# A change to a kernel

A Trainium2 kernel in raw Bass. Each change is traced through the code before it is run; then its result is given, and at the end why.

## The inputs

The reference program's inputs, by name, type and shape:

~~~text
x: float32 [16, 256, 256]
ctx_1024: float32 [16, 256, 256]
mask_BxS2_bk1: bool [16, 256]
L0_attn_A: float32 [64, 64]
L0_attn_Bm: float32 [256, 64]
L0_attn_W_imp: float32 [256, 64]
L0_attn_W_router: float32 [64, 256]
L0_attn_compress: float32 [64, 256, 128]
L0_attn_K: float32 [8192, 128]
L0_attn_V: float32 [8192, 256]
L0_xattn_Wq: float32 [256, 1024]
L0_xattn_Wkv: float32 [256, 2048]
L0_xattn_Wo: float32 [1024, 256]
L0_xattn_bo: float32 [256]
L0_ffn_controller: float32 [256, 32, 4]
L0_ffn_f1: float32 [256, 32, 4, 32]
L0_ffn_bias: float32 [32, 4, 32]
L0_ffn_f2: float32 [32, 4, 32, 256]
~~~

## The kernel

This version passes the check below. Parts that the changes do not touch are left out, as marked.

~~~python
from contextlib import ExitStack
import numpy as np
import concourse.bass as bass
from concourse import mybir
F32 = mybir.dt.float32
F32R = mybir.dt.float32r
U32 = mybir.dt.uint32
U8 = mybir.dt.uint8
ALU = mybir.AluOpType
ACT = mybir.ActivationFunctionType
AX = mybir.AxisListType.X
P = 128
B, S, D = 16, 256, 256
KT = D // P
TT = S // P
SD = 64
NC = 64
R = 128
NK = 8192
TOPK = 8
KW = 1024
H, DH = 16, 64
INNER = H * DH
NP = H // 2
GT = 32
SLOTS = 128
F = 32
NG = B * S // GT
NT = B * S // P
NQ = SLOTS // 4
RAD = 16
EPS = 1e-5
K_SCALE = float(R) ** -0.5
A_SCALE = float(DH) ** -0.5
E_LO, E_HI = float(np.exp(np.float32(-5.0))), float(np.exp(np.float32(5.0)))
PRE_PE = {k: n + 1 for n, k in enumerate(("scan1", "scan2", "hproj", "imp_pe", "impT_pe", "nw_pe", "nwT_pe"))}
PRE_DVE = {k: n + 1 for n, k in enumerate(("scan1_evac", "scan2_evac", "hm_evac", "imp_max", "imp_sm", "uw_done",
                                           "nw_done", "nd_done"))}
NG_SC = 8
CB = 512
CH = 2048
NCH = NK // CH
PER = CH // CB
SCORES = NK // CB
NEX = 10
U = 4
NX = 6
NF = 9
NI = 3
AHEAD = 12
def turn_jobs(c):
    cross, mid, prep, out = (0 <= c + n < B for n in (0, 1, 3, -1))
    jobs = []
    if c > 0 and cross:
        jobs += [("K", c, j) for j in range(4)]
    if out:
        jobs += [("WO", c - 1, t) for t in range(TT)]
    if cross:
        jobs += [("Q", c, j) for j in range(4)]
    if prep:
        jobs += [("q", c + 3, 0)]
    if cross:
        jobs += [("PV", c, j) for j in range(NP // 2)]
    if c == -1:
        jobs += [("K", 0, j) for j in range(4)]
    if mid:
        jobs += [("V", c + 1, j) for j in range(4)]
    return jobs
JOB = {key: n for n, key in enumerate(key for c in range(-3, B + 1) for key in turn_jobs(c))}
def build(nc, x, xT, xTs, ctxT, mcol, A, AT, BmT, WimpT, WrT, comp, KmT, V, Wq, Wk, Wv, Wo, bo, ctrl, f1, fb, f2,
          ident, eye2, tie, cidx, out):
    rsc = nc.dram_tensor("den_scratch", [4, 2, 4, S], F32, kind="Internal").ap()
    scd = nc.dram_tensor("shared_compress", [B * KT, P * R], F32, kind="Internal").ap()
    x2d = nc.dram_tensor("x2_scratch", [B * S, D], F32, kind="Internal").ap()
    with ExitStack() as ctx:
        names = {}
        def sem(name):
            if name not in names:
                names[name] = ctx.enter_context(nc.semaphore(name))
            return names[name]
        def sb(stack, name, shape, dt=F32):
            return stack.enter_context(nc.sbuf_tensor(name, shape, dt))
        def ps(name, cols):
            return ctx.enter_context(nc.psum_tensor(name, [P, cols], F32))
# ... lines 85 to 101 left out
        kl = sb(main, "keysT_lo", [P, NK], F32R)
        wh, wl = sb(main, "wqkv_hi", [P, 3, KT, INNER], F32R), sb(main, "wqkv_lo", [P, 3, KT, INNER], F32R)
        wo = sb(main, "wo", [P, NP, D])
        bob = sb(main, "bo_bcast", [P, D])
# ... lines 106 to 169 left out
        x1l = sb(work, "x1T_lo", [P, KT, S], F32R)
        ct = sb(work, "ctxT_in", [P, KT, S])
        cth, ctl = sb(work, "ctx_hi", [P, KT, S], F32R), sb(work, "ctx_lo", [P, KT, S], F32R)
        kt = sb(work, "kT", [P, NP, S])
        qt = sb(work, "qT_heads", [P, NP, S])
        vv = sb(work, "v", [P, KT, INNER])
        ex = [sb(work, f"exp{i}", [P, KT, S]) for i in range(NEX)]
        main.close()
# ... lines 178 to 212 left out
        def need(eng, name, v):
            if v > 0:
                eng.wait_ge(sem(name), v)
        def job_bank(key):
            return pp[JOB[key] % 2]
        def job_free(eng, key):
            need(eng, f"proj_free{JOB[key] % 2}", JOB[key] // 2)
        def job_full(eng, key):
            need(eng, f"proj_full{JOB[key] % 2}", JOB[key] // 2 + 1)
        def job_done(eng, key):
            need(eng, f"proj_free{JOB[key] % 2}", JOB[key] // 2 + 1)
        def full(key):
            return sem(f"proj_full{JOB[key] % 2}")
        def free(key):
            return sem(f"proj_free{JOB[key] % 2}")
        def score_block(c, e):
            n = 2 * SCORES * c + 3 * SCORES + AHEAD + e
            return n, n // (2 * SCORES), n // SCORES % TT, n % SCORES
        TURNS = range(-4, B + 1)
        def hidden_done(eng, q):
            need(eng, ("hidden_act", "hidden_dve")[q % 2], q // 2 + 1)
        def unit_done(eng, u):
            need(eng, ("ffn2_act", "ffn2_dve")[u % 2], u // 2 + 1)
        rt_bank = [sp_[0], sp_[1], bank4[:, 0, :], bank4[:, 2, :]]
        tr_bank = [bank4[:, 1, :], bank4[:, 3, :], sp_[0], sp_[1]]
        WCHUNKS = [(w, n, k) for n, w in ((2, Wv), (1, Wk), (0, Wq)) for k in range(KT)]
        @block.sync
        def _(sp):
            sp.dma_start(pw[:, 1, :], A).then_inc(sem("A_in"), 16)
            sp.dma_start(tpw[0][:, :], AT).then_inc(sem("A_in"), 16)
            sp.dma_start(bmt[:, :], BmT).then_inc(sem("bmt_in"), 16)
            for q in range(4):
                h, bs = q // 2, slice(q % 2 * 8, q % 2 * 8 + 8)
                sp.dma_start(xs[:, :, h, bs, :], xTs[:, :, h, bs, :]).then_inc(sem(f"xs_in{q}"), 16)
            for g in range(NG_SC):
# ... lines 248 to 256 left out
            sp.dma_start(sct[:, :, :], scd_v[0]).then_inc(sem("sct_in"), 16)
            for n, (w, i, k) in enumerate(WCHUNKS):
                sp.dma_start(wraw[:, 1, i, k, :], w[:, k * INNER:(k + 1) * INNER]).then_inc(sem(f"w_in{n}"), 16)
            sp.dma_start(wo[:, :, :], Wo).then_inc(sem("wo_in"), 16)
            sp.wait_ge(sem("main_ready"), 1)
            for c in TURNS:
                m, a, p = c + 1, c + 2, c - 1
                if 0 <= m < B:
                    need(sp, "ctx_lo", m)
                    sp.dma_start(ct[:, :, :], ctxT[:, :, m * S:(m + 1) * S]).then_inc(sem("ct_in"), 16)
                if 0 <= p < B:
                    need(sp, "x2_done", p + 1)
# ... lines 269 to 277 left out
                for h in range(2):
                    n = 2 * c + h
                    if 0 <= c < B:
# ... lines 281 to 284 left out
                        for o in range(2):
                            sp.dma_start(kt[64 * o:64 * o + 64, 4 * h:4 * h + 4, :],
                                         rsc[n % 4, o].unsqueeze(0).to_broadcast([64, 4, S])).then_inc(sem(f"rb_in{h}"), 16)
                    if h == 0 and 0 <= a < B:
                        need(sp, "x1_done", TT * a)
                        sp.dma_start(acc[:, 1, :], xn_v[a, 1]).then_inc(sem("xn_in1"), 16)
            sp.wait_ge(sem("x2_stored"), 16 * B)
            def pair_load(n):
                sp.dma_start(xb[n % NX][:, :, :], x2_t[n % B]).then_inc(sem(f"xb_in{n % NX}"), 16)
# ... lines 294 to 302 left out
            for n in range(NT):
                need(sp, "out_done", n + 1)
                sp.dma_start(out_t[n], oo[n % U][:, :]).then_inc(sem(f"out_stored{n % U}"), 16)
                if n % 2 == 1 and n // 2 + NX < B:
                    need(sp, "sum3", n + 1)
                    pair_load(B + n // 2 + NX)
# ... lines 309 to 311 left out
        def _(pe):
            def mm(o, l, r, start=True, stop=True):
                return nc.tensor.matmul(o, l, r, start=start, stop=stop, skip_group_check=True)
            def mm3(o, lh, ll, rh, rl, first, last):
                mm(o, lh, rh, start=first, stop=False)
                mm(o, lh, rl, start=False, stop=False)
                return mm(o, ll, rh, start=False, stop=last)
            def warm(n):
                for _ in range(n):
                    mm(pp[0][:, 0:P], hm[:, 0, 0:4, :].rearrange("p b m -> p (b m)"),
                       hm[:, 1, 0:4, :].rearrange("p b m -> p (b m)"))
            def power(r):
                if r:
                    pe.wait_ge(sem("pow_evac"), r)
                src, n = (pw, 1 << r) if r < 4 else (qw, 1 << (r - 4))
                m = 7 if r == 7 else n
                last = mm(scp[r % 2][:, 0:m * SD], tpw[r][:, :],
                          src[0:SD, 1:1 + m, :].rearrange("p a b -> p (a b)"))
                if r < 7:
                    last = mm(scp[r % 2][0:SD, 512:512 + 2 * SD], src[0:SD, n, :], tpw[r][:, :])
                last.then_inc(sem("pow_pe"), 1)
            def bm_powers(hf):
                for k in range(KT):
                    r = slice(k * SD, (k + 1) * SD)
                    last = mm((sp_, pp)[hf][k][:, :], bmt[r, :], pw[r, 8 * hf:8 * hf + 8, :].rearrange("p a b -> p (a b)"))
                last.then_inc(sem("ba_pe"), 1)
            def router(n):
                h, b0 = n // 2, n % 2 * 8
                for k in range(KT):
                    for o in range(2):
                        last = mm(rt_bank[n][o * NC:(o + 1) * NC, :], wrt[:, k, :], xs[:, k, h, b0 + o:b0 + 8:2, :],
                                  start=(k == 0), stop=(k == KT - 1))
                last.then_inc(sem("router_pe"), 1)
            def router_transpose(n):
                pe.wait_ge(sem("router_evac"), n + 1)
                for i in range(4):
                    last = nc.tensor.transpose(tr_bank[n][:, i * P:(i + 1) * P], rtT[:, n, i * P:(i + 1) * P], idn[:, :])
                last.then_inc(sem("routerT_pe"), 1)
# ... lines 350 to 391 left out
            for j in range(4):
                for k in range(KT):
                    for c in range(4):
                        b = 4 * c + j
                        last = mm(pp[0][32 * c:32 * c + 32, 0:S], hm[:, k, b, :], xs[:, k, :, b, :],
                                  start=(j == 0 and k == 0), stop=(j == 3 and k == KT - 1))
            last.then_inc(sem("pre_pe"), 1)
            router_transpose(3)
# ... lines 400 to 404 left out
            for t in range(TT):
                for b in range(B):
                    last = mm(pp[0][0:B, 0:NC], uwd[:, t, b * B:(b + 1) * B], rte[:, t * B + b, :],
                              start=(t == 0 and b == 0), stop=(t == TT - 1 and b == B - 1))
            last.then_inc(sem("pre_pe"), 1)
            pe.wait_ge(sem("pre_dve"), PRE_DVE["nw_done"])
# ... lines 411 to 425 left out
            pe.wait_ge(sem("main_ready"), 1)
            def score(c, e):
                n, batch, tile, r = score_block(c, e)
                if not 0 <= batch < B:
                    return
                if tile == 0 and r == 0:
                    job_done(pe, ("q", batch, 0))
                need(pe, "score_evac", n - 2)
                kc, tc = slice(r * CB, (r + 1) * CB), slice(tile * P, (tile + 1) * P)
                hi, lo = qth[batch % 2][:, tc], qtl[batch % 2][:, tc]
                mm3(scb[n % 3], hi, lo, kh[:, kc], kl[:, kc], True, True).then_inc(sem("score_full"), 1)
            def project(key, weight, cols, rh, rl):
                job_free(pe, key)
                for o in range(2):
                    cs = slice(cols + o * P, cols + (o + 1) * P)
                    for k in range(KT):
                        last = mm3(job_bank(key)[:, o * S:(o + 1) * S], wh[:, weight, k, cs], wl[:, weight, k, cs],
                                   rh[:, k, :], rl[:, k, :], k == 0, k == KT - 1)
                last.then_inc(full(key), 1)
            def x1_transpose(batch, tile):
                need(pe, "x1_done", TT * batch + tile + 1)
                need(pe, "exp_done", H * batch + tile - 1)
                for k in range(KT):
                    last = nc.tensor.transpose(sp_[tile][:, k * P:(k + 1) * P],
                                               x1[batch % 2][:, tile, k * P:(k + 1) * P], idn[:, :])
                last.then_inc(sem("x1T_pe"), 1)
            def sims(c, p):
                if p % 2 == 0:
                    job_done(pe, ("K", c, p // 2))
                    job_done(pe, ("Q", c, p // 2))
                need(pe, "exp_done", H * c + 2 * p)
                for k in range(KT):
                    for o in range(2):
                        r = slice(64 * o, 64 * o + 64)
                        last = mm(sp_[o][:, k * S:(k + 1) * S], kt[r, p, k * P:(k + 1) * P], qt[r, p, :])
                last.then_inc(sem("sim_full"), 1)
            def values(c, j):
                key = ("PV", c, j)
                if j == 0:
                    for i in range(4):
                        job_done(pe, ("V", c, i))
                job_free(pe, key)
                for p in (2 * j, 2 * j + 1):
                    need(pe, "clip_done", H * c + 2 * p + 2)
                    for k in range(KT):
                        for o in range(2):
                            h = 2 * p + o
                            last = mm(job_bank(key)[64 * o:64 * o + 64, (p % 2) * S:(p % 2 + 1) * S],
                                      vv[:, k, h * DH:(h + 1) * DH], ex[(H * c + h) % NEX][:, k, :],
                                      start=(k == 0), stop=(k == KT - 1))
                last.then_inc(full(key), 1)
            def denominators(c, h):
                need(pe, "rden_done", 2 * c + h)
                for j in range(2):
                    for k in range(KT):
                        for q in range(4):
                            last = mm(den[32 * q:32 * q + 32, :], sel[:, j, :],
                                      ex[(H * c + 8 * h + 4 * j + q) % NEX][:, k, :],
                                      start=(j == 0 and k == 0), stop=(j == 1 and k == KT - 1))
                last.then_inc(sem("den_full"), 1)
            def shared_q(batch):
                key = ("q", batch, 0)
                need(pe, "xt_in", 16 * (batch + 1))
                need(pe, "sct_in", 16 * (batch + 1))
                job_free(pe, key)
                for k in range(KT):
                    last = mm(job_bank(key)[:, 0:S], sct[:, k, :], xt[:, k, :], k == 0, k == KT - 1)
                last.then_inc(full(key), 1)
            for c in TURNS:
                m, a, p = c + 1, c + 2, c - 1
                cross, mid, prep, out = (0 <= b < B for b in (c, m, a + 1, p))
                if cross:
                    need(pe, "ctx_lo", c + 1)
                for j in range(4):
                    if cross and c > 0:
                        project(("K", c, j), 1, 2 * j * P, cth, ctl)
                    score(c, j)
                for tile in range(TT):
                    if out:
                        key = ("WO", p, tile)
                        need(pe, "wo_in", 16)
                        need(pe, "ot_done", 2 * (p + 1))
                        job_free(pe, key)
                        for n in range(NP):
                            last = mm(job_bank(key)[:, 0:D], qt[:, n, tile * P:(tile + 1) * P], wo[:, n, :],
                                      start=(n == 0), stop=(n == NP - 1))
                        last.then_inc(full(key), 1)
                    score(c, 4 + 2 * tile)
                    score(c, 5 + 2 * tile)
                if cross:
                    need(pe, "x1_lo", TT * (c + 1))
                for j in range(4):
                    if cross and j == 3:
                        sims(c, 0)
                    if cross:
                        project(("Q", c, j), 0, 2 * j * P, x1h, x1l)
                    score(c, 8 + j)
                if prep:
                    shared_q(a + 1)
                for j in range(NP // 2):
                    if cross and j:
                        sims(c, 2 * j)
                        values(c, j - 1)
                        if j == 2:
                            denominators(c, 0)
                    if cross:
                        sims(c, 2 * j + 1)
                    for e in range(4):
                        score(c, 12 + 4 * j + e)
                    if c == -1 and j == 1:
                        need(pe, "ctx_lo", 1)
                        need(pe, "w_lo", len(WCHUNKS))
                        project(("K", 0, 0), 1, 0, cth, ctl)
                        project(("K", 0, 1), 1, 2 * P, cth, ctl)
                    if c == -1 and j == 2:
                        project(("K", 0, 2), 1, 4 * P, cth, ctl)
                        project(("K", 0, 3), 1, 6 * P, cth, ctl)
                if cross:
                    values(c, NP // 2 - 1)
                    denominators(c, 1)
                if mid:
                    need(pe, "ctx_lo", m + 1)
                    need(pe, "w_lo", len(WCHUNKS))
                for j in range(4):
                    if mid:
                        key, tile, hf = ("V", m, j), j // 2, j % 2
                        job_free(pe, key)
                        for k in range(KT):
                            tc, cs = slice(tile * P, (tile + 1) * P), slice(hf * 512, (hf + 1) * 512)
                            last = mm3(job_bank(key)[:, :], cth[:, k, tc], ctl[:, k, tc], wh[:, 2, k, cs],
                                       wl[:, 2, k, cs], k == 0, k == KT - 1)
                        last.then_inc(full(key), 1)
                    score(c, 28 + j)
                if mid:
                    x1_transpose(m, 0)
                    x1_transpose(m, 1)
            def x2_transpose(j):
                need(pe, "x2T_evac", j - 1)
                need(pe, f"xb_in{j % NX}", 16 * (j // NX + 1))
                for t in range(2):
                    for k in range(KT):
                        last = nc.tensor.transpose(sp_[j % 2][:, (2 * k + t) * P:(2 * k + t + 1) * P],
                                                   xb[j % NX][:, t, k * P:(k + 1) * P], idn[:, :])
                last.then_inc(sem("x2T_pe"), 1)
            def logit(j):
                need(pe, "ctr_in", 16)
                need(pe, "x2T_evac", j + 1)
                need(pe, "logits", j)
                for k in range(KT):
                    last = mm(pp[0][:, 0:2 * P], ctr[:, k, :], xbt[j % 2][:, k, :, :].rearrange("p t s -> p (t s)"),
                              k == 0, k == KT - 1)
                last.then_inc(sem("logit_pe"), 1)
            def perm_transpose(j):
                need(pe, "perm_done", j + 1)
                need(pe, "perm_evac", j)
                for t in range(2):
                    last = nc.tensor.transpose(pp[1][:, t * P:(t + 1) * P], pma[:, (2 * j + t) * P:(2 * j + t + 1) * P],
                                               idn[:, :])
                last.then_inc(sem("perm_pe"), 1)
            def dispatch(j):
# ... lines 586 to 588 left out
                for t in range(2):
                    for k in range(KT):
                        c0 = (2 * t + k) * P
                        for g in range(4):
                            r = slice(GT * g, GT * (g + 1))
                            last = mm(bank4[:, g, c0:c0 + SLOTS], xb[j % NX][r, t, k * P:(k + 1) * P],
                                      pt[j % 2][r, t, :])
                last.then_inc(sem("disp_pe"), 1)
            def expert_in(q):
# ... lines 598 to 601 left out
                for k in range(KT):
                    for s in range(4):
                        r = slice(F * s, F * (s + 1))
                        last = mm(pp[q % 2][r, 0:NG], f1q[j % NF][:, k, i * P + F * s:i * P + F * (s + 1)], dtt[:, k, :, 4 * q + s, :], k == 0, k == KT - 1)
                last.then_inc(sem("ffn1_pe"), 1)
            def expert_out(j):
# ... lines 608 to 613 left out
                for i in range(2):
                    for k in range(KT):
                        for s in range(4):
                            r = slice(F * s, F * (s + 1))
                            c0 = s % 2 * CB + (2 * i + k) * NG
                            last = mm(set2[(2 * j + s // 2) % 3][:, c0:c0 + NG], f2q[j % NF][r, i, k * P:(k + 1) * P],
                                      hb[(2 * j + i) % 4][r, :])
                last.then_inc(sem("ffn2_pe"), 1)
            def inter_transpose(n):
                need(pe, "inter_evac", n - 2)
                for g in range(4):
                    for k in range(KT):
                        c0 = g * D + k * P
                        last = nc.tensor.transpose(set2[n % 3][:, c0:c0 + P], dtt[:, k, 2 * n + g // 2, :, g % 2], idn[:, :])
                last.then_inc(sem("inter_pe"), 1)
            def collect(n):
                need(pe, "inter_evac", n + 1)
                need(pe, "sum3", n - 1)
                for g in range(4):
                    t0 = n * P + GT * g
                    last = mm(pp[n % 2][GT * g:GT * (g + 1), 0:D], pma[:, t0:t0 + GT], it_[n % NI][:, g, :])
                last.then_inc(sem("comb_pe"), 1)
# ... lines 636 to 661 left out
        def _(act):
# ... lines 663 to 665 left out
            def key_hi(n):
                act.wait_ge(sem(f"k_in{n}"), 16)
                nc.scalar.copy(kh[:, n * KW:(n + 1) * KW], kraw[:, n * KW:(n + 1) * KW]).then_inc(sem("k_hi"), 1)
            def router_exp(n):
                act.wait_ge(sem("router_sub"), n + 1)
                nc.scalar.activation(rte[:, 8 * n:8 * n + 8, :], rte[:, 8 * n:8 * n + 8, :], ACT.Exp)\
                    .then_inc(sem("router_exp"), 1)
            def router_out(n):
                act.wait_ge(sem("router_pe"), n + 1)
                nc.scalar.copy(rtT[:, n, :], rt_bank[n]).then_inc(sem("router_evac"), 1)
            for hf in range(2):
                act.wait_ge(sem("ba_pe"), hf + 1)
                for k in range(KT):
                    nc.scalar.copy(ba[:, k, 8 * hf:8 * hf + 8, :].rearrange("p a b -> p (a b)"), (sp_, pp)[hf][k][:, :])\
                        .then_inc(sem("ba_evac"), 1)
            router_out(0)
# ... lines 682 to 700 left out
            for g in range(0, NG_SC, 2):
                act.wait_ge(sem("sc_pe"), g + 1)
                nc.scalar.copy(scs[:, g * 512:(g + 1) * 512], bank4[:, g % 4, :]).then_inc(sem("sc_act"), 1)
            act.wait_ge(sem("main_ready"), 1)
            def weight_hi(n):
                w, i, k = WCHUNKS[n]
                act.wait_ge(sem(f"w_in{n}"), 16)
                nc.scalar.copy(wh[:, i, k, :], wraw[:, 1, i, k, :]).then_inc(sem("w_hi"), 1)
            def weights8(batch, tile):
                need(act, "idx_done", TT * batch + tile + 1)
                nc.scalar.activation(w8[:, tile, :], v8[:, tile, :], ACT.Exp, bias=nb[:, tile:tile + 1], scale=K_SCALE,
                                     accum_out=wsum[:, tile, 0:1]).then_inc(sem("w8_exp"), 1)
            def score_out(c, e):
                n, batch, tile, r = score_block(c, e)
                if not 0 <= batch < B:
                    return
                need(act, "score_full", n + 1)
                if n % PER == 0:
                    need(act, "cand_done", n // PER - 1)
                i = n % PER
                nc.scalar.copy(srow[n // PER % 2][:, i * CB:(i + 1) * CB], scb[n % 3]).then_inc(sem("score_evac"), 1)
            def x1_hi(batch, tile):
                need(act, "x1T_pe", TT * batch + tile + 1)
                nc.scalar.copy(x1h[:, :, tile * P:(tile + 1) * P],
                               sp_[tile][:, 0:D].rearrange("p (k s) -> p k s", k=KT)).then_inc(sem("x1_hi"), 1)
            def exps(c, p):
                need(act, "sim_full", NP * c + p + 1)
                for o in range(2):
                    i = H * c + 2 * p + o
                    need(act, "den_full", (i - NEX) // 8 + 1)
                    nc.scalar.activation(ex[i % NEX][:, :, :].rearrange("p k s -> p (k s)"), sp_[o][:, :],
                                         ACT.Exp, scale=A_SCALE).then_inc(sem("exp_done"), 1)
            def heads_out(key, to):
                job_full(act, key)
                nc.scalar.copy(to, job_bank(key)[:, :]).then_inc(free(key), 1)
            for c in TURNS:
                m, a = c + 1, c + 2
                cross, mid, prep = (0 <= b < B for b in (c, m, a + 1))
                for j in range(4):
                    if cross and c > 0:
                        need(act, "ot_done", 2 * (c - 1) + 1 + j // 2)
                        heads_out(("K", c, j), kt[:, 2 * j:2 * j + 2, :].rearrange("p a s -> p (a s)"))
                    score_out(c, j)
                for e in range(4, 8):
                    score_out(c, e)
                for j in range(4):
                    if cross and j == 3:
                        exps(c, 0)
                    if cross:
                        heads_out(("Q", c, j), qt[:, 2 * j:2 * j + 2, :].rearrange("p a s -> p (a s)"))
                    score_out(c, 8 + j)
                    if mid and j == 1:
                        weights8(m, 1)
                if prep:
                    key = ("q", a + 1, 0)
                    job_full(act, key)
                    nc.scalar.copy(qth[(a + 1) % 2][:, :], job_bank(key)[:, 0:S]).then_inc(sem("q_hi"), 1)
                for j in range(NP // 2):
                    if cross and j:
                        exps(c, 2 * j)
                        heads_out(("PV", c, j - 1), qt[:, 2 * j - 2:2 * j, :].rearrange("p a s -> p (a s)"))
                    if cross:
                        exps(c, 2 * j + 1)
                    for e in range(4):
                        score_out(c, 12 + 4 * j + e)
                    if c == -2 and j < 3:
                        weight_hi(2 * j)
                        weight_hi(2 * j + 1)
                    if mid and j == 0:
                        need(act, "ct_in", 16 * (m + 1))
                        nc.scalar.copy(cth[:, :, :], ct[:, :, :]).then_inc(sem("ctx_hi"), 1)
                    if c == -1 and 1 <= j <= 2:
                        for i in (2 * j - 2, 2 * j - 1):
                            heads_out(("K", 0, i), kt[:, 2 * i:2 * i + 2, :].rearrange("p a s -> p (a s)"))
                if cross:
                    heads_out(("PV", c, NP // 2 - 1), qt[:, NP - 2:NP, :].rearrange("p a s -> p (a s)"))
                for j in range(4):
                    if mid:
                        heads_out(("V", m, j), vv[:, j // 2, 512 * (j % 2):512 * (j % 2) + 512])
                    score_out(c, 28 + j)
                    if 0 <= a < B and j == 1:
                        weights8(a, 0)
                if mid:
                    x1_hi(m, 0)
                    x1_hi(m, 1)
            def x2T_out(j):
                need(act, "x2T_pe", j + 1)
                need(act, "logit_pe", j - 1)
                nc.scalar.copy(xbt[j % 2][:, :, :, :].rearrange("p k t s -> p (k t s)"), sp_[j % 2])\
                    .then_inc(sem("x2T_evac"), 1)
            def perm_out(j):
                need(act, "perm_pe", j + 1)
                need(act, "disp_pe", j - 1)
                nc.scalar.copy(pt[j % 2][:, :, :].rearrange("p t s -> p (t s)"), pp[1][:, 0:2 * P])\
                    .then_inc(sem("perm_evac"), 1)
            def disp_out(j):
                need(act, "disp_pe", j + 1)
                for t in range(2):
                    last = nc.scalar.copy(dtt[:, :, 4 * j + 2 * t + 0, :, :],
                                          bank4[:, 0:2, t * D:(t + 1) * D].rearrange("p g (k s) -> p k s g", k=KT))
                last.then_inc(sem("disp_act"), 1)
            def hidden(q):
                need(act, "ffn1_pe", q + 1)
                need(act, "ffn2_pe", q // 2 - 1)
                nc.scalar.activation(hb[q % 4][:, :], pp[q % 2][:, 0:NG], ACT.Relu, bias=fbt[:, q:q + 1])\
                    .then_inc(sem("hidden_act"), 1)
            def expert_evac(u):
                need(act, "ffn2_pe", u // 2 + 1)
                src = set2[u % 3].rearrange("p (s i k n g) -> p i k n s g", s=2, i=2, k=KT, g=2)
                for i in range(2):
                    s0 = 4 * u + 4 * i
                    last = nc.scalar.copy(dtt[:, :, :, s0:s0 + 2, :], src[:, i])
                last.then_inc(sem("ffn2_act"), 1)
            def inter_out(n):
                need(act, "inter_pe", n + 1)
                need(act, "comb_pe", n - NI + 1)
                for i in range(2):
                    last = nc.scalar.copy(it_[n % NI][:, 2 * i:2 * i + 2, :].rearrange("p g d -> p (g d)"),
                                          set2[n % 3][:, i * CB:(i + 1) * CB])
                last.then_inc(sem("inter_evac"), 1)
# ... lines 821 to 837 left out
        def _(dve):
            def after(name, ins, n):
                ins.then_inc(sem(name), 1)
                dve.wait_ge(sem(name), n)
# ... lines 842 to 845 left out
            def power(r):
                dve.wait_ge(sem("pow_pe"), r + 1)
                dst, n = (pw, 1 << r) if r < 4 else (qw, 1 << (r - 4))
                m = 7 if r == 7 else n
                last = nc.vector.tensor_copy(dst[:, n + 1:n + 1 + m, :].rearrange("p a b -> p (a b)"),
                                             scp[r % 2][:, 0:m * SD])
# ... lines 852 to 856 left out
            def router(n):
                dve.wait_ge(sem("routerT_pe"), n + 1)
                src = tr_bank[n].rearrange("p (g n) -> p g n", n=NC)
                after("router_max", nc.vector.tensor_reduce(rmx[:, 8 * n:8 * n + 8], src, AX, ALU.max), n + 1)
                nc.vector.tensor_tensor(rte[:, 8 * n:8 * n + 8, :], src,
                                        rmx[:, 8 * n:8 * n + 8].unsqueeze(2).to_broadcast([P, 8, NC]),
                                        ALU.subtract).then_inc(sem("router_sub"), 1)
            def router_sum(n):
                dve.wait_ge(sem("router_exp"), n + 1)
                nc.vector.tensor_reduce(rsm[:, 8 * n:8 * n + 8], rte[:, 8 * n:8 * n + 8, :], AX, ALU.add)\
                    .then_inc(sem("router_sum"), 1)
# ... lines 868 to 924 left out
            def own(ins):
                n_own[0] += 1
                ins.then_inc(sem("own"), 1)
                dve.wait_ge(sem("own"), n_own[0])
            def candidates(c, s):
                g = NCH * TT * c + 3 * NCH + AHEAD // PER + s
                batch, tile, i = g // (NCH * TT), g // NCH % TT, g % NCH
                if not 0 <= batch < B:
                    return
                cs = slice(8 * i, 8 * i + 8)
                need(dve, "score_evac", PER * (g + 1))
                own(nc.vector.max(cv[:, tile, cs], srow[g % 2][:, :]))
                nc.vector.max_index(ci[:, tile, cs], cv[:, tile, cs], srow[g % 2][:, :]).then_inc(sem("cand_done"), 1)
            def merge(batch, tile):
                need(dve, "cand_done", NCH * (TT * batch + tile + 1))
                own(nc.vector.max(v8[:, tile, :], cv[:, tile, :]))
                nc.vector.tensor_scalar(nb[:, tile:tile + 1], v8[:, tile, 0:1], -K_SCALE, None, ALU.mult)
                own(nc.vector.max_index(p8[:, :], v8[:, tile, :], cv[:, tile, :]))
                nc.vector.tensor_tensor(cf[:, :], ci[:, tile, :], cix[:, 0, :], ALU.add)
                own(nc.vector.tensor_tensor(eq[:, :, :], cix[:, 1, :].unsqueeze(1).to_broadcast([P, TOPK, NCH * 8]),
                                            p8[:, :].unsqueeze(2).to_broadcast([P, TOPK, NCH * 8]), ALU.is_equal))
                own(nc.vector.tensor_tensor(eq[:, :, :], eq[:, :, :],
                                            cf[:, :].unsqueeze(1).to_broadcast([P, TOPK, NCH * 8]), ALU.mult))
                with nc.allow_low_precision(reason="one index below 2^24 and zeros: exact"):
                    nc.vector.tensor_reduce(i8[:, tile, :], eq[:, :, :], AX, ALU.add).then_inc(sem("idx_done"), 1)
            def value_sum(batch, tile, ks):
                if ks[0] == 0:
                    need(dve, "w8_exp", TT * batch + tile + 1)
                    own(nc.vector.reciprocal(wsum[:, tile, 1:2], wsum[:, tile, 0:1]))
                    own(nc.vector.tensor_scalar(w8[:, tile, :], w8[:, tile, :], wsum[:, tile, 1:2], None, ALU.mult))
                    need(dve, f"xn_in{tile}", 16 * (batch + 1))
                    need(dve, "vg_in", 16 * TOPK * (TT * batch + tile + 1))
                for k in ks:
                    own(nc.vector.scalar_tensor_tensor(acc[:, tile, :], vg[:, k, :], w8[:, tile, k:k + 1],
                                                       acc[:, tile, :], ALU.mult, ALU.add))
                if ks[-1] == TOPK - 1:
                    own(nc.vector.bn_stats(st[:, tile, :], acc[:, tile, :]))
                    own(nc.vector.bn_aggr(ag[:, tile, :], st[:, tile, :]))
                    nc.vector.tensor_scalar(ve[:, tile:tile + 1], ag[:, tile, 1:2], EPS, None, ALU.add)\
                        .then_inc(sem("sum_done"), 1)
            def value_norm(batch, tile):
                need(dve, "rstd1", TT * batch + tile + 1)
                need(dve, "x2_stored", 16 * (batch - 1))
                nc.vector.tensor_scalar(x1[batch % 2][:, tile, :], acc[:, tile, :], ag[:, tile, 0:1],
                                        rs[:, tile:tile + 1], ALU.subtract, ALU.mult).then_inc(sem("x1_done"), 1)
            def x1_lo(batch, tile):
                need(dve, "x1_hi", TT * batch + tile + 1)
                need(dve, "rden_stored", 16 * 2 * batch)
                ts = slice(tile * P, (tile + 1) * P)
                nc.vector.tensor_tensor(x1l[:, :, ts], sp_[tile][:, 0:D].rearrange("p (k s) -> p k s", k=KT),
                                        x1h[:, :, ts].bitcast(F32), ALU.subtract).then_inc(sem("x1_lo"), 1)
            def den_inverse(c, h):
                n = 2 * c + h
                need(dve, "den_full", n + 1)
                need(dve, "rden_stored", 16 * n)
                nc.vector.reciprocal(rden[:, :], den).then_inc(sem("rden_done"), 1)
            def residual2(batch, tile, z):
                key = ("WO", batch, tile)
                job_full(dve, key)
                nc.vector.tensor_tensor(z[:, tile, :], job_bank(key)[:, 0:D], z[:, tile, :], ALU.add)\
                    .then_inc(free(key), 1)
            for c in TURNS:
                m, a, p = c + 1, c + 2, c - 1
                cross, mid, attn, prep, out = (0 <= b < B for b in (c, m, a, a + 1, p))
                if mid:
                    value_sum(m, 0, range(TOPK))
                candidates(c, 0)
                z = x1[p % 2]
                if out:
                    need(dve, "bo_done", p + 1)
                    residual2(p, 0, z)
                if mid:
                    merge(m, 1)
                if out:
# ... lines 999 to 1006 left out
                candidates(c, 2)
                if prep:
                    key = ("q", a + 1, 0)
                    need(dve, "q_hi", a + 2)
                    nc.vector.tensor_tensor(qtl[(a + 1) % 2][:, :], job_bank(key)[:, 0:S],
                                            qth[(a + 1) % 2][:, :].bitcast(F32), ALU.subtract).then_inc(free(key), 1)
                if out:
                    need(dve, "rstd2", p + 1)
                    for tile in range(TT):
                        last = nc.vector.tensor_scalar(z[:, tile, :], z[:, tile, :], ag2[:, tile, 0:1],
                                                       rs2[:, tile:tile + 1], ALU.subtract, ALU.mult)
                    last.then_inc(sem("x2_done"), 1)
                candidates(c, 3)
                if mid:
                    value_norm(m, 0)
                    value_sum(m, 1, range(TOPK))
                candidates(c, 4)
                if cross:
                    den_inverse(c, 0)
                if attn:
                    merge(a, 0)
                if mid:
                    value_norm(m, 1)
                candidates(c, 5)
                if cross:
                    den_inverse(c, 1)
                candidates(c, 6)
                candidates(c, 7)
                if mid:
                    x1_lo(m, 0)
                    x1_lo(m, 1)
            def perm(j):
                need(dve, "logit_pe", j + 1)
                src = pp[0][:, 0:2 * P].rearrange("p (g t) -> p g t", t=GT)
                after("logits", nc.vector.tensor_tensor(lg[:, :, :], src,
                                                        tiet[:, :].unsqueeze(1).to_broadcast([P, 8, GT]), ALU.add), j + 1)
                own(nc.vector.tensor_reduce(mx[:, :], lg[:, :, :], AX, ALU.max))
                after("perm_done", nc.vector.tensor_tensor(
                    pma[:, 2 * j * P:2 * (j + 1) * P].rearrange("p (g t) -> p g t", t=GT), lg[:, :, :],
                    mx[:, :].unsqueeze(2).to_broadcast([P, 8, GT]), ALU.is_equal), j + 1)
            def disp_out(j):
                need(dve, "disp_pe", j + 1)
                for t in range(2):
                    last = nc.vector.tensor_copy(dtt[:, :, 4 * j + 2 * t + 1, :, :],
                                                 bank4[:, 2:4, t * D:(t + 1) * D].rearrange("p g (k s) -> p k s g", k=KT))
                last.then_inc(sem("disp_dve"), 1)
            def hidden(q):
                need(dve, "ffn1_pe", q + 1)
                need(dve, "ffn2_pe", q // 2 - 1)
                nc.vector.tensor_scalar(hb[q % 4][:, :], pp[q % 2][:, 0:NG], fbt[:, q:q + 1], 0.0, ALU.add, ALU.max)\
                    .then_inc(sem("hidden_dve"), 1)
            def expert_evac(u):
                need(dve, "ffn2_pe", u // 2 + 1)
                src = set2[u % 3].rearrange("p (s i k n g) -> p i k n s g", s=2, i=2, k=KT, g=2)
                for i in range(2):
                    s0 = 4 * u - 2 + 4 * i
                    last = nc.vector.tensor_copy(dtt[:, :, :, s0:s0 + 2, :], src[:, i])
                last.then_inc(sem("ffn2_dve"), 1)
            def residual(n):
                u = n % U
                need(dve, "comb_pe", n + 1)
                x = B + n // 2
                need(dve, f"xb_in{x % NX}", 16 * (x // NX + 1))
                after("sum3", nc.vector.tensor_tensor(zz[u][:, :], pp[n % 2][:, 0:D], xb[x % NX][:, n % 2, :], ALU.add), n + 1)
                own(nc.vector.bn_stats(st3[u][:, :], zz[u][:, :]))
                need(dve, "rstd3", n - U + 1)
                nc.vector.bn_aggr(ag3[u][:, :], st3[u][:, :]).then_inc(sem("aggr3"), 1)
            def norm3(n):
                u = n % U
                need(dve, "aggr3", n + 1)
                need(dve, "rstd3", n + 1)
                need(dve, f"out_stored{u}", 16 * (n // U))
                nc.vector.tensor_scalar(oo[u][:, :], zz[u][:, :], ag3[u][:, 0:1], rs3[u][:, :], ALU.subtract,
                                        ALU.mult).then_inc(sem("out_done"), 1)
# ... lines 1081 to 1099 left out
        def _(pool):
            for n in range(NK // KW):
                pool.wait_ge(sem("k_hi"), n + 1)
                ks = slice(n * KW, (n + 1) * KW)
                nc.gpsimd.tensor_tensor(kl[:, ks], kraw[:, ks], kh[:, ks].bitcast(F32), ALU.subtract)\
                    .then_inc(sem("k_lo"), 1)
            pool.wait_ge(sem("main_ready"), 1)
            for n, (w, i, k) in enumerate(WCHUNKS):
                pool.wait_ge(sem("w_hi"), n + 1)
                nc.gpsimd.tensor_tensor(wl[:, i, k, :], wraw[:, 1, i, k, :], wh[:, i, k, :].bitcast(F32),
                                        ALU.subtract).then_inc(sem("w_lo"), 1)
            def gather(batch, tile, ks):
                if ks[0] == 0:
                    need(pool, "sum_done", TT * batch + tile)
                    need(pool, "idx_done", TT * batch + tile + 1)
                for k in ks:
                    pool.indirect_dma_start(out=vg[:, k, :], out_offset=None, in_=V_rows,
                                            in_offset=bass.IndirectOffsetOnAxis(ap=i8[:, tile, k:k + 1], axis=0))\
                        .then_inc(sem("vg_in"), 16)
            def rstd1(batch, tile):
                need(pool, "sum_done", TT * batch + tile + 1)
                nc.gpsimd.tensor_tensor(rs[:, tile:tile + 1], ve[:, tile:tile + 1], neghalf[:, 0:1], ALU.pow)\
                    .then_inc(sem("rstd1"), 1)
            for c in TURNS:
                m, a, p = c + 1, c + 2, c - 1
                cross, mid, attn, out = (0 <= b < B for b in (c, m, a, p))
                if cross:
                    need(pool, "x1T_pe", TT * (c + 1))
                    for tile in range(TT):
# ... lines 1129 to 1179 left out
def kernel(**inp):
# ... lines 1181 to 1183 left out
    def tiled(w):
        n = w.shape[1]
        return w.reshape(KT, P, n).transpose(1, 0, 2)
# ... lines 1187 to 1223 left out
    for name, v in arrays.items():
        v = np.ascontiguousarray(v)
        feed[f"in_{name}"] = v
        args.append(nc.dram_tensor(f"in_{name}", v.shape, _mybir.dt.from_np(v.dtype), kind="ExternalInput").ap())
    o = nc.dram_tensor("out_x3", (B * S, D), _mybir.dt.float32, kind="ExternalOutput").ap()
# ... lines 1229 to 1232 left out
~~~

## The check

Each version is built for the chip and then run in the instruction-level simulator with its race detector on. The run must end, and the outputs must be finite and agree with the reference within bounds. A version can fail by a data race, a semaphore race, a deadlock, NaN or inf, wrong values, a read of memory that it has not written, or a refusal by the build. The simulator fills memory that was never written with NaN and refuses most reads of bytes that still belong to an earlier tile.

## Change 1, to the kernel above

~~~diff
--- before.py
+++ after.py
@@ -59,10 +59,10 @@
         jobs += [("Q", c, j) for j in range(4)]
     if prep:
         jobs += [("q", c + 3, 0)]
+    if c == -1:
+        jobs += [("K", 0, j) for j in range(4)]
     if cross:
         jobs += [("PV", c, j) for j in range(NP // 2)]
-    if c == -1:
-        jobs += [("K", 0, j) for j in range(4)]
     if mid:
         jobs += [("V", c + 1, j) for j in range(4)]
     return jobs
@@ -228,6 +228,10 @@
         def score_block(c, e):
             n = 2 * SCORES * c + 3 * SCORES + AHEAD + e
             return n, n // (2 * SCORES), n // SCORES % TT, n % SCORES
+        def blocks(c):
+            if c == 0:
+                return [0, 0], [1, 1, 1, 1], [6, 6, 6, 6], [1, 1, 1, 1]
+            return [4, 4], [1, 1, 1, 1], [4, 4, 4, 4], [1, 1, 1, 1]
         TURNS = range(-4, B + 1)
         def hidden_done(eng, q):
             need(eng, ("hidden_act", "hidden_dve")[q % 2], q // 2 + 1)
@@ -442,6 +446,14 @@
                         last = mm3(job_bank(key)[:, o * S:(o + 1) * S], wh[:, weight, k, cs], wl[:, weight, k, cs],
                                    rh[:, k, :], rl[:, k, :], k == 0, k == KT - 1)
                 last.then_inc(full(key), 1)
+            def project_value(batch, j):
+                key, tile, hf = ("V", batch, j), j // 2, j % 2
+                job_free(pe, key)
+                for k in range(KT):
+                    tc, cs = slice(tile * P, (tile + 1) * P), slice(hf * 512, (hf + 1) * 512)
+                    last = mm3(job_bank(key)[:, :], cth[:, k, tc], ctl[:, k, tc], wh[:, 2, k, cs], wl[:, 2, k, cs],
+                               k == 0, k == KT - 1)
+                last.then_inc(full(key), 1)
             def x1_transpose(batch, tile):
                 need(pe, "x1_done", TT * batch + tile + 1)
                 need(pe, "exp_done", H * batch + tile - 1)
@@ -494,12 +506,15 @@
             for c in TURNS:
                 m, a, p = c + 1, c + 2, c - 1
                 cross, mid, prep, out = (0 <= b < B for b in (c, m, a + 1, p))
+                early, query, couple, value = blocks(c)
+                place = iter(range(2 * SCORES))
                 if cross:
                     need(pe, "ctx_lo", c + 1)
                 for j in range(4):
                     if cross and c > 0:
                         project(("K", c, j), 1, 2 * j * P, cth, ctl)
-                    score(c, j)
+                    if early[0]:
+                        score(c, next(place))
                 for tile in range(TT):
                     if out:
                         key = ("WO", p, tile)
@@ -510,8 +525,8 @@
                             last = mm(job_bank(key)[:, 0:D], qt[:, n, tile * P:(tile + 1) * P], wo[:, n, :],
                                       start=(n == 0), stop=(n == NP - 1))
                         last.then_inc(full(key), 1)
-                    score(c, 4 + 2 * tile)
-                    score(c, 5 + 2 * tile)
+                    for _ in range(early[1] // 2):
+                        score(c, next(place))
                 if cross:
                     need(pe, "x1_lo", TT * (c + 1))
                 for j in range(4):
@@ -519,7 +534,8 @@
                         sims(c, 0)
                     if cross:
                         project(("Q", c, j), 0, 2 * j * P, x1h, x1l)
-                    score(c, 8 + j)
+                    for _ in range(query[j]):
+                        score(c, next(place))
                 if prep:
                     shared_q(a + 1)
                 for j in range(NP // 2):
@@ -530,33 +546,30 @@
                             denominators(c, 0)
                     if cross:
                         sims(c, 2 * j + 1)
-                    for e in range(4):
-                        score(c, 12 + 4 * j + e)
-                    if c == -1 and j == 1:
+                    for _ in range(couple[j]):
+                        score(c, next(place))
+                    if c == -1:
                         need(pe, "ctx_lo", 1)
                         need(pe, "w_lo", len(WCHUNKS))
-                        project(("K", 0, 0), 1, 0, cth, ctl)
-                        project(("K", 0, 1), 1, 2 * P, cth, ctl)
-                    if c == -1 and j == 2:
-                        project(("K", 0, 2), 1, 4 * P, cth, ctl)
-                        project(("K", 0, 3), 1, 6 * P, cth, ctl)
+                        for i in (2 * j, 2 * j + 1):
+                            if i < 4:
+                                project(("K", 0, i), 1, 2 * i * P, cth, ctl)
+                            else:
+                                project_value(0, i - 4)
                 if cross:
                     values(c, NP // 2 - 1)
                     denominators(c, 1)
-                if mid:
+                if c == -1:
+                    x1_transpose(0, 0)
+                    x1_transpose(0, 1)
+                if mid and m:
                     need(pe, "ctx_lo", m + 1)
-                    need(pe, "w_lo", len(WCHUNKS))
                 for j in range(4):
-                    if mid:
-                        key, tile, hf = ("V", m, j), j // 2, j % 2
-                        job_free(pe, key)
-                        for k in range(KT):
-                            tc, cs = slice(tile * P, (tile + 1) * P), slice(hf * 512, (hf + 1) * 512)
-                            last = mm3(job_bank(key)[:, :], cth[:, k, tc], ctl[:, k, tc], wh[:, 2, k, cs],
-                                       wl[:, 2, k, cs], k == 0, k == KT - 1)
-                        last.then_inc(full(key), 1)
-                    score(c, 28 + j)
-                if mid:
+                    if mid and m:
+                        project_value(m, j)
+                    for _ in range(value[j]):
+                        score(c, next(place))
+                if mid and m:
                     x1_transpose(m, 0)
                     x1_transpose(m, 1)
             def x2_transpose(j):
@@ -723,6 +736,11 @@
                 need(act, "x1T_pe", TT * batch + tile + 1)
                 nc.scalar.copy(x1h[:, :, tile * P:(tile + 1) * P],
                                sp_[tile][:, 0:D].rearrange("p (k s) -> p k s", k=KT)).then_inc(sem("x1_hi"), 1)
+            def context_hi(batch):
+                need(act, "ct_in", 16 * (batch + 1))
+                nc.scalar.copy(cth[:, :, :], ct[:, :, :]).then_inc(sem("ctx_hi"), 1)
+            def value_out(batch, j):
+                heads_out(("V", batch, j), vv[:, j // 2, 512 * (j % 2):512 * (j % 2) + 512])
             def exps(c, p):
                 need(act, "sim_full", NP * c + p + 1)
                 for o in range(2):
@@ -736,19 +754,25 @@
             for c in TURNS:
                 m, a = c + 1, c + 2
                 cross, mid, prep = (0 <= b < B for b in (c, m, a + 1))
+                early, query, couple, value = blocks(c)
+                place = iter(range(2 * SCORES))
+                if c == -1:
+                    context_hi(0)
                 for j in range(4):
                     if cross and c > 0:
                         need(act, "ot_done", 2 * (c - 1) + 1 + j // 2)
                         heads_out(("K", c, j), kt[:, 2 * j:2 * j + 2, :].rearrange("p a s -> p (a s)"))
-                    score_out(c, j)
-                for e in range(4, 8):
-                    score_out(c, e)
+                    if early[0]:
+                        score_out(c, next(place))
+                for _ in range(early[1]):
+                    score_out(c, next(place))
                 for j in range(4):
                     if cross and j == 3:
                         exps(c, 0)
                     if cross:
                         heads_out(("Q", c, j), qt[:, 2 * j:2 * j + 2, :].rearrange("p a s -> p (a s)"))
-                    score_out(c, 8 + j)
+                    for _ in range(query[j]):
+                        score_out(c, next(place))
                     if mid and j == 1:
                         weights8(m, 1)
                 if prep:
@@ -761,26 +785,32 @@
                         heads_out(("PV", c, j - 1), qt[:, 2 * j - 2:2 * j, :].rearrange("p a s -> p (a s)"))
                     if cross:
                         exps(c, 2 * j + 1)
-                    for e in range(4):
-                        score_out(c, 12 + 4 * j + e)
+                    for _ in range(couple[j]):
+                        score_out(c, next(place))
+                    if c == -1:
+                        for i in (2 * j, 2 * j + 1):
+                            if i < 4:
+                                heads_out(("K", 0, i), kt[:, 2 * i:2 * i + 2, :].rearrange("p a s -> p (a s)"))
+                            else:
+                                value_out(0, i - 4)
                     if c == -2 and j < 3:
                         weight_hi(2 * j)
                         weight_hi(2 * j + 1)
-                    if mid and j == 0:
-                        need(act, "ct_in", 16 * (m + 1))
-                        nc.scalar.copy(cth[:, :, :], ct[:, :, :]).then_inc(sem("ctx_hi"), 1)
-                    if c == -1 and 1 <= j <= 2:
-                        for i in (2 * j - 2, 2 * j - 1):
-                            heads_out(("K", 0, i), kt[:, 2 * i:2 * i + 2, :].rearrange("p a s -> p (a s)"))
+                    if mid and m and j == 0:
+                        context_hi(m)
                 if cross:
                     heads_out(("PV", c, NP // 2 - 1), qt[:, NP - 2:NP, :].rearrange("p a s -> p (a s)"))
+                if c == -1:
+                    x1_hi(0, 0)
+                    x1_hi(0, 1)
                 for j in range(4):
-                    if mid:
-                        heads_out(("V", m, j), vv[:, j // 2, 512 * (j % 2):512 * (j % 2) + 512])
-                    score_out(c, 28 + j)
+                    if mid and m:
+                        value_out(m, j)
+                    for _ in range(value[j]):
+                        score_out(c, next(place))
                     if 0 <= a < B and j == 1:
                         weights8(a, 0)
-                if mid:
+                if mid and m:
                     x1_hi(m, 0)
                     x1_hi(m, 1)
             def x2T_out(j):
@@ -1016,12 +1046,14 @@
                         last = nc.vector.tensor_scalar(z[:, tile, :], z[:, tile, :], ag2[:, tile, 0:1],
                                                        rs2[:, tile:tile + 1], ALU.subtract, ALU.mult)
                     last.then_inc(sem("x2_done"), 1)
+                if c == 0:
+                    den_inverse(c, 0)
                 candidates(c, 3)
                 if mid:
                     value_norm(m, 0)
                     value_sum(m, 1, range(TOPK))
                 candidates(c, 4)
-                if cross:
+                if cross and c > 0:
                     den_inverse(c, 0)
                 if attn:
                     merge(a, 0)
@@ -1030,9 +1062,12 @@
                 candidates(c, 5)
                 if cross:
                     den_inverse(c, 1)
+                if c == -1:
+                    x1_lo(0, 0)
+                    x1_lo(0, 1)
                 candidates(c, 6)
                 candidates(c, 7)
-                if mid:
+                if mid and m:
                     x1_lo(m, 0)
                     x1_lo(m, 1)
             def perm(j):
~~~

### Trace

1. Hunks, in order.
- `turn_jobs`: the four `("K", 0, j)` keys of turn -1 move ahead of PV. `JOB` numbers, hence `pp` banks and `proj_full`/`proj_free` counts, stay as they were, since `cross` is false in turn -1 and there are no PV keys there.
- `blocks(c)`: new per-turn counts of score blocks, touching `scb`, `srow`, `score_full`, `score_evac`.
- `project_value` on PE: the V projection taken out as a helper.
- PE turn loop: scores are taken from `place`. In turn -1, K and V of batch 0 go between the couples, and both `x1_transpose(0, ·)` come before the last four scores.
- ACT helpers `context_hi` and `value_out`.
- ACT turn loop: the same counts. `context_hi(0)` opens turn -1, and K, V and `x1_hi(0, ·)` move earlier.
- DVE: `den_inverse(0, 0)` moves before `candidates(0, 3)`, and `x1_lo(0, ·)` before `candidates(-1, 6)`.

2. Does every turn still emit 32 blocks? For c = 0: `early` 0 + 0, `query` 4, `couple` 24, `value` 4, which is 32. Otherwise: `if early[0]` gives one for each of four j, then 4, 4, 16, 4, which is again 32. PE takes `early[1] // 2` = 2 in each of two tiles, 4 in all. ACT takes `early[1]` = 4. The iterators never run dry, and both engines see the same sequence of e.

3. Do the job numbers follow the issue order in turn -1? With c = -1, `cross` and `out` are false. The keys are ("q", 2, 0), K 0 to 3, then V of batch 0, 0 to 3. PE calls `shared_q(2)`, then in couple j the indices 2j and 2j+1: K0, K1, K2, K3, V0 to V3. ACT drains in that same order, and DVE frees q through `free(key)`. Banks alternate and counts rise by one, so the numbering agrees.

4. Do V and K of batch 0 read written operands? PE executes `need(pe, "ctx_lo", 1)` and `need(pe, "w_lo", len(WCHUNKS))` in couple 0, ahead of all of them. The second block's removed `w_lo` wait is covered by this earlier one, since `w_lo` only rises. ACT `context_hi(0)` waits for `ct_in` 16, which SP issues in turn -1 with m = 0 and no earlier `ctx_lo` to wait for. The lines that raise `ctx_lo` are left out, so its place on its queue cannot be traced.

5. Does the moved x1 path of batch 0 close in turn -1? `x1_transpose(0, tile)` waits for `x1_done` 1 and 2. DVE gives those in `value_norm(0, 0)` and `value_norm(0, 1)`, both before `candidates(-1, 5)`. By then PE has issued places 0 to 27. `score_block(-1, e)` gives n = -32 + 60 + e = 28 + e, so n reaches 55.
`candidates(-1, 4)` has g = -8 + 15 + 4 = 11 and needs `score_evac` 48, reached at e = 19. `candidates(-1, 5)` needs 52, e = 23. Both lie inside the couples. ACT's `n % PER == 0` gate at n = 52 needs `cand_done` 12, which is g = 11. That too precedes `value_norm(0, 1)`. ACT then runs `x1_hi(0, ·)`, DVE runs `x1_lo(0, ·)` and goes on to g = 13, which needs 56 (e = 27). No printed line makes this a cycle.

6. Now turn 0, first trip. `score_block(0, e)` gives n = 60 + e. PE has no K (c > 0 is false) and no WO (p = -1), and `early` is empty. It waits for `x1_lo` 2, raised in turn -1, and issues Q0, place 0, Q1, place 1, and so on.

7. ACT in turn 0: nothing is evacuated before the query loop. At j = 0 it does `heads_out(("Q", 0, 0))` and one `score_out`, e = 0, n = 60, `score_evac` 61. At j = 1 it does Q1 and e = 1, n = 61, `score_evac` 62. Then comes the unchanged line `if mid and j == 1: weights8(m, 1)`, with m = 1 and `mid` true. Before the change, twelve places were split so that e = 0 to 9 had been copied here. Now it is only e = 0 and 1. Is that enough for what `weights8` waits on?

8. `weights8(1, 1)` executes `need(act, "idx_done", TT * batch + tile + 1)`, which is 2 + 1 + 1 = 4. The `idx_done` increments come from `merge`: (0, 0) in turn -2 makes 1, (0, 1) and (1, 0) in turn -1 make 2 and 3, and `merge(1, 1)` in turn 0 makes 4. The fourth is therefore exactly `merge(1, 1)`, which no other line can replace.

9. `merge(1, 1)` waits for `cand_done` at NCH * (2 + 1 + 1) = 16. Valid candidates begin at g = 0 and each raises the count by one, so 16 means g = 15. With AHEAD // PER = 3, `candidates(0, 0)` has g = 12 + 3 + 0 = 15. It stands just before `merge(m, 1)` on DVE and executes `need(dve, "score_evac", PER * (g + 1))`, which is 64.

10. Who brings `score_evac` to 64? Valid blocks begin at n = 0, so the count after block n is n + 1, and 64 needs n = 63, e = 3. ACT copies e = 2 at query j = 2 and e = 3 at j = 3. Both stand after `weights8(1, 1)` on ACT. Could ACT pass over the wait? The Trainium skill states that each engine has its own instruction stream and its own program counter, and describes ScalarE's queue as strict FIFO. The later copies cannot run first, and `score_evac` is raised by `score_out` alone.

11. The cycle: ACT at `idx_done` 4 needs DVE's `merge(1, 1)`. DVE stands at `score_evac` 64 inside `candidates(0, 0)`, ahead of that merge. The count is 62. PE can push blocks 62 and 63 into `scb`, but it cannot raise `score_evac`. Can a prior count be larger? Turn -1 ends at n = 59, `score_evac` 60, so 62 is exact.

12. Other turns: at c = 1, e = 0 to 9 are copied before `weights8(2, 1)`, and `candidates(1, 0)` needs only e = 3. At c = -1 the same holds. Only c = 0 has the short head.

13. Remaining place: DVE `den_inverse(0, 0)` before `candidates(0, 3)` waits for `den_full` 1, raised after `sims(0, 4)` in couple 2. It lies later on a queue that has already stopped, so it does not decide anything.

14. Weighing: the closed cycle in turn 0 depends on no timing, since each wait has a single source standing behind another wait. The unseen `ctx_lo` order is only a possibility. Turn -1 shows no race or bad read in the printed lines before it. The forecast is that the run stops in turn 0 with ACT and DVE waiting on each other.

Verdict before the run: it deadlocks (chance of passing: 3 in 100).

### Result

The version deadlocked.

~~~text
DeadlockException: Deadlock detected!
simulate(): machine quiescent with 52 timeline(s) still parked — deadlock:
  core 0 I-109: parked on SemWait { wait: SyncWait { sync_type: semaphore, id: 128, ant_name: Some("proj_full1"), wait_mode: sem_ge_imm, wait_value: Some(8), wait_reg: None }, receive_overhead_ns: 0 }
  core 0 I-12641: parked on SemWait { wait: SyncWait { sync_type: semaphore, id: 173, ant_name: Some("score_evac"), wait_mode: sem_ge_imm, wait_value: Some(64), wait_reg: None }, receive_overhead_ns: 7 }
  core 0 I-1267: parked on SemWait { wait: SyncWait { sync_type: semaphore, id: 174, ant_name: Some("proj_free1"), wait_mode: sem_ge_imm, wait_value: Some(7), wait_reg: None }, receive_overhead_ns: 29 }
[cut]
~~~

## Trying a fix

Steps 7 to 11 found this. The `score_evac` 64 wait is DVE in `candidates(0, 0)`; `proj_free1` 7 fits PE in `shared_q(3)`, behind Q2's copy. `proj_full1` 8 likely belongs to a left-out wait for that q job. The text is cut. `weights8(1, 1)` must follow the copy of place 3.

~~~diff
--- before.py
+++ after.py
@@ -774,5 +774,5 @@
                     for _ in range(query[j]):
                         score_out(c, next(place))
-                    if mid and j == 1:
+                    if mid and j == (3 if c == 0 else 1):
                         weights8(m, 1)
                 if prep:
~~~

In turn 0 ACT copies places 0 to 3 first, so `score_evac` reaches 64, `merge(1, 1)` brings `idx_done` to 4, and `w8_exp` 4 still precedes `value_sum(1, 1)`. Other turns keep their order. The remaining risk is the early `den_inverse(0, 0)`: its `den_full` 1 needs `clip_done` 8, and if the left-out clips stand behind `rstd1(1, 1)` on their queue, a second cycle appears. Chance of passing: 77 in 100.

The patched version passed the check.

The run confirms the cause and shows that the early `den_inverse(0, 0)` closes no second cycle in the simulator; the patched version was not run on a chip. The patch cures the fault and keeps every part of the change. In turn 0 `exps(0, 1)` stands behind the wait for `merge(1, 1)`, as it did before the patch, while `exps(0, 0)` no longer does. By the printed waits, a place after couple 0's copies would also do. ACT's own wait for `idx_done` 4 is not among the three printed waits; it follows from the code, and the patched run bears it out. The owner of `proj_full1` 8 was a guess at left-out lines.

## Why change 1 failed

The rule is that a wait holds back everything behind it on its engine; it comes from the code's waits and from the strict FIFO that the Trainium skill gives for ScalarE. Before the change, turn 0 copied places 0 to 9 ahead of `weights8(1, 1)`, six more than the four that `candidates(0, 0)` needs, so the copies on which the wait's source depends stood in front of it. A chip would likely hang too (not run).

The trace in hindsight. The forecast before the run was right, by the true cause. Steps 7 to 11 decided it. Step 4 left the raising of `ctx_lo` open because those lines are left out. The patched version keeps the same opening of turn -1, so its run closes that doubt in the simulator. The earlier `den_inverse(0, 0)` of step 13 also stays in the patched version and did not block it.

To carry over. When work is redistributed between phases of an in-order engine's program, recount for each special turn how many increments precede every unchanged wait, and follow that wait through the other engine back to what the first engine still has to issue.
